# A change to a kernel

A Trainium2 kernel in raw Bass. Each change is traced through the code before it is run; then its result is given, and at the end why.

## The inputs

From the reference program:

~~~python
kernel_name = 'mk_macaron_d1_jaxref_r8_966a44'
_drawn_inputs = setup_inputs
def setup_inputs(seed: int=0):
    np.random.seed(seed)
    _w = jnp.asarray
    def _L0_attn_setup():
        import jax, jax.numpy as jnp
        import numpy as np
        HIDDEN = 256
        KEY_DIM = 256
        NUM_HEADS = 16
        EPS = 1e-05
        def rms_norm(x, w, eps=EPS):
            ms = jnp.mean(x * x, axis=-1, keepdims=True)
            return x * jax.lax.rsqrt(ms + eps) * w
        key = jax.random.key(seed)
        ks = jax.random.split(key, 6)
        bound = 1.0 / np.sqrt(HIDDEN)
        x = jax.random.normal(ks[0], (2, 256, HIDDEN), dtype=jnp.float32)
        rms_w = jnp.ones((HIDDEN,), dtype=jnp.float32)
        Wq = jax.random.uniform(ks[1], (HIDDEN, KEY_DIM), jnp.float32, -bound, bound)
        Wk = jax.random.uniform(ks[2], (HIDDEN, KEY_DIM), jnp.float32, -bound, bound)
        Wv = jax.random.uniform(ks[3], (HIDDEN, KEY_DIM), jnp.float32, -bound, bound)
        Wo = jax.random.uniform(ks[4], (KEY_DIM, HIDDEN), jnp.float32, -bound, bound)
        return {'x': x, 'rms_w': rms_w, 'Wq': Wq, 'Wk': Wk, 'Wv': Wv, 'Wo': Wo}
    _L0_attn_in = _L0_attn_setup()
    def _L0_ffn_setup():
        import jax, jax.numpy as jnp
        import numpy as np
        B, S, D, FF, E = (4, 256, 256, 1024, 2)
        key = jax.random.key(seed)
        k0, k1, k2, k3, k4 = jax.random.split(key, 5)
        s = 0.02
        return {'hidden_states': jax.random.normal(k0, (B, S, D), jnp.float32), 'gate_w': jax.random.normal(k1, (E, D), jnp.float32) * s, 'w_gate': jax.random.normal(k2, (E, FF, D), jnp.float32) * s, 'w_up': jax.random.normal(k3, (E, FF, D), jnp.float32) * s, 'w_down': jax.random.normal(k4, (E, D, FF), jnp.float32) * s}
    _L0_ffn_in = _L0_ffn_setup()
    _d = {'L0_attn_x': _L0_attn_in['x'], 'L0_attn_rms_w': _L0_attn_in['rms_w'], 'L0_attn_Wq': _L0_attn_in['Wq'], 'L0_attn_Wk': _L0_attn_in['Wk'], 'L0_attn_Wv': _L0_attn_in['Wv'], 'L0_attn_Wo': _L0_attn_in['Wo'], 'L0_ffn_gate_w': _L0_ffn_in['gate_w'], 'L0_ffn_w_gate': _L0_ffn_in['w_gate'], 'L0_ffn_w_up': _L0_ffn_in['w_up'], 'L0_ffn_w_down': _L0_ffn_in['w_down']}
    _x0 = _d['L0_attn_x']
    _d['L0_attn_x'] = jax.random.normal(jax.random.fold_in(jax.random.key(seed), 1), (8, 512, 256), dtype=_x0.dtype)
    del _x0
    return _d
def setup_inputs(seed=0):
    import zlib
    import numpy as np
    out = dict(_drawn_inputs(seed))
    spreads = {'L0_attn_rms_w': (1.0, 0.6)}
    factors = {'L0_attn_Wq': 8.0,
     'L0_attn_Wk': 8.0,
     'L0_attn_Wv': 2.836,
     'L0_attn_Wo': 2.777,
     'L0_ffn_gate_w': 5.196,
     'L0_ffn_w_gate': 3.817,
     'L0_ffn_w_up': 3.774,
     'L0_ffn_w_down': 3.773}
    for name, (base, spread) in spreads.items():
        noise = np.random.default_rng([zlib.crc32(name.encode()), seed]).standard_normal(out[name].shape)
        drawn = base * np.exp(spread * noise) if base else spread * noise
        out[name] = jnp.asarray(drawn.astype(out[name].dtype))
    for name, factor in factors.items():
        out[name] = (out[name] * factor).astype(out[name].dtype)
    return out
~~~

## The kernel

This version passes the check below. Parts that the changes do not touch are left out, as marked.

~~~python
from contextlib import ExitStack
import concourse.bass as bass
from concourse import mybir
F32 = mybir.dt.float32
F32R = mybir.dt.float32r
BF16 = mybir.dt.bfloat16
F16 = mybir.dt.float16
I32 = mybir.dt.int32
ALU = mybir.AluOpType
ACT = mybir.ActivationFunctionType
AX = mybir.AxisListType
P = 128
B, S, D = 8, 512, 256
E, FF = 2, 1024
H = 16
HD = D // H
T = S // P
KB = D // P
FB = FF // P
EPS = 1e-5
HUGE = 3e38
QPART = [0, 1, 0, 1]
KPART = [0, 0, 1, 1]
ROWS = HD * len(QPART)
MAX_ROWS = 3
MAX_AT_ROW = ROWS + 1
VW = 2 * HD + 1
HALVES = 2
HH = H // HALVES
GROUPS = 4
HG = H // GROUPS
PAIRS = HG // 2
ATTN_EXP = 5
MAX_SCALE = 2.0**15
TWO_SCALES = 2.0**113 * (1 + 0x7800 / 2**23)
WQ, WK, WV, WO = 0, D, 2 * D, 3 * D
QF = FB // 2
WE = 2 * 2 * KB * FF
DE = 2 * FB * D
XSCALE = 2.0**11
H_SCALE = 2.0**-54
PASSES = [[("first", 0)], [("first", 1)], [("first", 2), ("first", 3)], [("first", 4), ("first", 5)], [("second", 0)],
          [("second", 1)], [("first", 6)], [("first", 7), ("second", 2)], [("second", 3), ("second", 4)],
          [("second", 5)], [("second", 6)], [("second", 7)]]
ITEMS = [(n, i, what, b) for n, batches in enumerate(PASSES) for i, (what, b) in enumerate(batches)]
ITEM_OF = {(what, b): k for k, (n, i, what, b) in enumerate(ITEMS)}
SLOTS = [T * len(batches) + 1 for batches in PASSES]
ITEM_AT, SLOT_AT = [0], [0]
# ... lines 49 to 51 left out
UNITS = [(n, s, q) for n, slots in enumerate(SLOTS) for s in range(slots) for q in range(2)]
MAX_SLOTS = max(SLOTS)
PLACES = MAX_SLOTS * P
MAX_COUNT = 2**10
XBUFS = 6
ROUTES = 4
ONES_UNIT = 8
SPARE = [u for u, (n, s, q) in enumerate(UNITS)
         if q == 1 and n in (0, 1, len(PASSES) - 1) and (n, s) != (1, SLOTS[1] - 1)]
LAST_EARLY = max(u for u in SPARE if UNITS[u][0] < 2)
FIRST_LATE = min(u for u in SPARE if UNITS[u][0] >= 2)
S_FILLS = [[(0, 3, 0)], [(1, 3, 0)], [(0, 2, 0), (0, 0, 384)], [(1, 2, 0), (1, 0, 384)], [(0, 1, 0), (1, 1, 256)]]
ST_FILLS = [[(0, 0, 0)], [(1, 0, 0)], [(0, 1, 0), (0, 3, 384)], [(1, 1, 0), (1, 3, 384)], [(0, 2, 0), (1, 2, 256)]]
KINDS = len(S_FILLS)
FILLS = KINDS * PAIRS
PARTS = B * GROUPS
PROJ = [("q", 0), ("k", 0), ("v", 0), ("v", 1), ("q", 1), ("k", 1)]
NP = len(PROJ)
GU_PIECES, DOWN_PIECES = 8, 4
PIECES = GU_PIECES + DOWN_PIECES + KB
UNIT_POINTS = 6
SLOT_POINTS = 2 * UNIT_POINTS
PASS_AT = [SLOT_POINTS * at for at in SLOT_AT[:4]] + [336, 396, 462, 522, 630, 738, 798, 865]
PART_AT = 115
PART_POINTS = 21
FILL_POINTS = PART_POINTS / 10
LEAD = 33
PAIR_LAG = 9
NORM_AT = [-40, -39.5, -38.5, -36, -34, -32.4]
RESIDUAL_AT = -33
PROJ_AT = [-30.7, -28.2, -25.7, -23.2, -20.7, -18.2]
STORE_LAG = 1.0
QK_IN_AT = [-22, -16, -14, -14]
MAX_PARTS_AT = 21.5
ROW_MAX_AT = 24
SOFTMAX_AT = 31
PV_LAG = 3
OUT_AT = [122, 123.5, 125.5, 127.5]
ROUTE_STEPS = [("l_stats", 0, 0.0), ("l_stats", 1, 0.5), ("l_rstd", 0, 1.5), ("l_norm", 0, 4.0),
               ("l_split", 0, 6.0), ("l_dlogit", 0, 6.5), ("l_exp", 0, 10.5), ("l_prefix", 0, 11.0),
               ("l_pos", 0, 11.2), ("l_coef", 0, 13.0), ("l_scatter", 0, 14.5), ("l_load", 0, 19.0)]
START_AT = {("l_stats", 0): -60, ("l_stats", 1): -59.9, ("l_rstd", 0): -59.8, ("l_norm", 0): -59.7,
            ("l_split", 0): -59.6, ("l_dlogit", 0): -56.5, ("l_exp", 0): -56.4, ("l_prefix", 0): -55.9,
            ("l_pos", 0): -55.8, ("l_coef", 0): 20, ("l_scatter", 0): -55, ("l_load", 0): -54}
MAX_AT = [-59, -58, -57, -56, -55, -54, -53, -52, -51.2, -51, -46.8, -46.6]
SCALE_AT = [-50.5, 3.9, 23]
SPLIT_AT = [-50, -49, -48, -47, -46, 1.2, 2.2, 4, 5, 7, 13, 15, 26, 28]
def part_at(p, point):
    return PART_AT + PART_POINTS * p + point
def master():
    plan = []
    def put(at, *stage):
        plan.append((at, len(plan), stage))
    for u, (n, s, q) in enumerate(UNITS):
        p = PASS_AT[n] + SLOT_POINTS * s + UNIT_POINTS * q
        if s == 0 and q == 1:
            put(p, "flags", n)
        for kb in range(KB):
            put(p + kb, "gate", u, kb)
            put(p + 2 + kb, "up", u, kb)
            put(p + 10 + kb, "down", u, kb)
        put(p + 5.5, "h_split", u)
        if q:
            put(p + 11.3, "y_out", u // 2)
            put(p + 12.3, "y_store", u // 2)
    for k, (n, i, what, b) in enumerate(ITEMS):
        end = PASS_AT[n] + SLOT_POINTS * SLOTS[n] + 5.2 * i
        put(end + 8, "y_gather", k)
        put(end + 13, "x_update", k)
        at = PASS_AT[n] - LEAD - PAIR_LAG * (len(PASSES[n]) - 1 - i)
        if what == "second":
            at = max(at, part_at(GROUPS * b, OUT_AT[3] + 1))
        elif b >= 2:
            put(at - 8, "x_load", b)
        for stage, part, off in ROUTE_STEPS:
            if stage == "l_load":
                if i == len(PASSES[n]) - 1:
                    put(START_AT[stage, part] if n == 0 else at + off, stage, n)
            else:
                put(START_AT[stage, part] if n == 0 else at + off, stage, k, part)
    for w, at in enumerate(MAX_AT):
        put(at, "w_max", w)
    for k, at in enumerate(SCALE_AT):
# ... lines 135 to 138 left out
    for b in range(B):
        first = GROUPS * b
        norm = [("stats", b, 0), ("stats", b, 1), ("rstd", b), ("norm", b), ("transpose", b, "attn", 0),
                ("transpose", b, "attn", 1)]
        for where, stage in zip(NORM_AT, norm):
            put(part_at(first, where), *stage)
        put(part_at(first, RESIDUAL_AT), "residual", b)
        for m in range(NP):
            put(part_at(first, PROJ_AT[m]), "proj", b, m)
            put(part_at(first, PROJ_AT[m] + STORE_LAG), "qk_store", b, m)
        out = [("transpose", b, "o", 0), ("transpose", b, "o", 1), ("out_proj", b, 0), ("out_proj", b, 1)]
        for where, stage in zip(OUT_AT, out):
            put(part_at(first, where), *stage)
    for p in range(PARTS):
        put(part_at(p, QK_IN_AT[p % GROUPS]), "qk_in", p)
        for f in range(FILLS):
            put(part_at(p, f * FILL_POINTS), "scores", p, f)
            at = part_at(p, SOFTMAX_AT + (f + 0.5) * FILL_POINTS)
            put(at, "scores_t", p, f)
            put(at, "exp", p, f)
            put(at + FILL_POINTS, "p_lo", p, f)
            put(at + PV_LAG * FILL_POINTS - 0.2, "pv", p, f)
            if f % KINDS == KINDS - 1:
                put(at + PV_LAG * FILL_POINTS + 0.8, "o_norm", p, f // KINDS)
        put(part_at(p, MAX_PARTS_AT), "max_parts", p)
        put(part_at(p, ROW_MAX_AT), "row_max", p)
    return [stage for _, _, stage in sorted(plan)]
class Links:
    def __init__(self, eng, sem):
        self.eng, self.sem, self.n = eng, sem, 0
    def __call__(self, ins):
        self.n += 1
        ins.then_inc(self.sem, 1)
        self.eng.wait_ge(self.sem, self.n)
def macaron(nc, x, rms_w, gate_w, w_gate, w_up, w_down, w_attn, out):
    with ExitStack() as ctx:
        def sb(name, shape, dt):
            return ctx.enter_context(nc.sbuf_tensor(name, shape, dt))
        def bank(name):
            return ctx.enter_context(nc.psum_tensor(name, [P, S], F32))
        def sem(name):
            return ctx.enter_context(nc.semaphore(name))
        def sems(name, n):
            return [sem(f"{name}{i}") for i in range(n)]
        w16 = sb("w16", [P, E * WE], F16)
        wd16 = sb("wd16", [P, E * DE], F16)
        wa_hi = sb("wa_hi", [P, KB, 4 * D], F32R)
        wa_lo = sb("wa_lo", [P, KB, 4 * D], F32R)
        x_buf = [sb(f"x_buf{n}", [P, T, D], F32) for n in range(XBUFS)]
        o_buf = sb("o_buf", [P, T, D], F32)
        xn_f = sb("xn_f", [P, T, D], F32)
        xs = sb("xs", [P, T, 2, D], F16)
        x_t = [sb(f"x_t{n}", [P, 2 * KB * PLACES], F16) for n in range(2)]
        ys = [sb(f"ys{n}", [P, D], F32) for n in range(2)]
        yt = sb("yt", [P, T, D], F32)
        xt_hi = sb("xt_hi", [P, KB, S], F32R)
        xt_lo = sb("xt_lo", [P, KB, S], F32R)
        hid = sb("hid", [P, 2, S], F32)
        h_hi = sb("h_hi", [P, 2, S], F16)
        h_lo = sb("h_lo", [P, 2, S], BF16)
        qt = sb("qt", [P, H, S], F16)
        kt = sb("kt", [P, H, S], F16)
        v_parts = [sb(f"v_parts{n}", [P, T, H, VW], F16) for n in range(2)]
        area = sb("area", [P, 11 * S], F32)
        xn = area[:, 0:T * D].rearrange("p (i d) -> p i d", i=T)
        qk_parts = area[:, 2 * S:4 * S].bitcast(F16).rearrange("p (c r n) -> p c r n", c=2, r=2)
        p_f32 = area[:, 4 * S:7 * S].rearrange("p (r n) -> p r n", r=3)
        p_f16 = area[:, 7 * S:11 * S].bitcast(F16).rearrange("p (k r n) -> p k r n", k=2, r=4)
        p_hi, p_lo = p_f16[:, 0], p_f16[:, 1]
        ident = sb("ident", [P, P], F32)
# ... lines 209 to 213 left out
        w_diff = sb("w_diff", [P, D], F32)
        rms_col = sb("rms_col", [P, KB], F32)
        minus_half = sb("minus_half", [P, T], F32)
        junk = sb("junk", [P, D], BF16)
# ... lines 218 to 224 left out
        row_min = sb("row_min", [P, 2, HG, T], F32)
# ... lines 226 to 248 left out
        w_max1 = sb("w_max1", [P, 3], F32)
        wa_max = sb("wa_max", [P, KB], F32)
        rms_abs = sb("rms_abs", [P, KB], F32)
        w_top = sb("w_top", [1, 1], F32)
        w_exp = sb("w_exp", [1, 2], I32)
# ... lines 254 to 263 left out
        qk_scratch = nc.dram_tensor("qk_scratch", [2 * HALVES, 2, HH, HD, S], F16, kind="Internal").ap()
        max_scratch = nc.dram_tensor("max_scratch", [GROUPS, MAX_ROWS * HG * T, P], F16, kind="Internal").ap()
        x_sorted = [nc.dram_tensor(f"x_sorted{n}", [PLACES, 2 * D], F16, kind="Internal").ap() for n in range(2)]
        y_sorted = [nc.dram_tensor(f"y_sorted{n}", [PLACES, D], F32, kind="Internal").ap() for n in range(2)]
        w_in = sems("w_in", PIECES)
        small_in, x_in, x_out = sem("small_in"), sems("x_in", B), sems("x_out", B)
        max_saved, max_in = sem("max_saved"), sem("max_in")
        qk_saved, qk_loaded = sems("qk_saved", HALVES), sems("qk_loaded", GROUPS)
        zeroed, scattered, xt_loaded = sems("zeroed", 2), sem("scattered"), sem("xt_loaded")
        y_saved, gathered = sems("y_saved", 2), sem("gathered")
        const_ready, ones_ready, diff_ready = sem("const_ready"), sem("ones_ready"), sem("diff_ready")
        zero_ready, v_ones_ready = sem("zero_ready"), sem("v_ones_ready")
        w_sum_done, w_max_done, w_top_done, w_two_done, w_scale_done = (
            sem("w_sum_done"), sem("w_max_done"), sem("w_top_done"), sem("w_two_done"), sem("w_scale_done"))
        w_two_out = sem("w_two_out")
        w_hi_done, w_ready = sem("w_hi_done"), sem("w_ready")
        l_stats, l_rstd, l_xn, l_hi, l_lo = sem("l_stats"), sem("l_rstd"), sem("l_xn"), sem("l_hi"), sem("l_lo")
        l_dlogit, l_exp, l_prefix, l_pos = sem("l_dlogit"), sem("l_exp"), sem("l_prefix"), sem("l_pos")
        stats_done, rstd_done, res_scale_done = sem("stats_done"), sem("rstd_done"), sem("res_scale_done")
# ... lines 283 to 286 left out
        h_hi_done, h_lo_done = sem("h_hi_done"), sem("h_lo_done")
        down_done, y_copied, x_updated = sem("down_done"), sem("y_copied"), sem("x_updated")
        proj_done, part1_done, part2_done = sem("proj_done"), sem("part1_done"), sem("part2_done")
        s_done, max_done, max_parts_done, mt_done, max_rows_done = (
# ... lines 291 to 296 left out
        def flat(ap):
            return ap.rearrange("p a b -> p (a b)")
        def w_at(kind, part, kb, f):
            return ((kind * 2 + part) * KB + kb) * FF + f
        def wd_at(part, f):
            return (part * FB + f) * D
# ... lines 303 to 323 left out
        halves = (range(T // 2), range(T // 2, T))
        def x_of(b):
            return x_buf[b % XBUFS]
        sets = {st[1:3]: n for n, st in enumerate([st for st in order if st[0] == "transpose" and st[3] == 0])}
        free, last = {}, None
        for st in order:
# ... lines 330 to 337 left out
        def lo_of(f):
            if f % KINDS == KINDS - 1:
                return lo_pool_done, f // KINDS + 1
            return lo_done, f - f // KINDS + 1
        def y_stores(n, parity):
            return 16 * ((SLOT_AT[n + 1] + 1 - parity) // 2)
        def gate_bank(u):
            return ps_s if u in SPARE else ps_g
        def up_bank(u):
            return ps_st if u in SPARE else ps_u
        def bank_user(u):
            same = [v for v in range(max(u - 2, 0), u) if (v in SPARE) == (u in SPARE)]
            return same[-1] if same else None
        def x_t_of(n):
            return x_t[n % 2][:, 0:2 * KB * P * SLOTS[n]].rearrange("p (c t) -> p c t", c=2 * KB)
        block = ctx.enter_context(nc.Block())
        @block.sync
        def _(sp):
            def batch_view(ap, b):
                return ap[b].rearrange("(i p) d -> p i d", p=P)
            sp.dma_start(x_of(0)[:], batch_view(x, 0)).then_inc(x_in[0], 16)
            sp.dma_start(o_buf[:, 0:E, :], gate_w.partition_broadcast(P)).then_inc(small_in, 16)
            sp.dma_start(rms_col[:], rms_w).then_inc(small_in, 16)
            def zero(n, blocks):
                for i in blocks:
                    sp.dma_start(x_sorted[n][i * P:(i + 1) * P, :], yt[:, 0, :].bitcast(F16)).then_inc(zeroed[n], 16)
            for w in range(PIECES):
                sp.dma_start(stage[w], raw[w]).then_inc(w_in[w], 16)
                if w == GU_PIECES // 2 - 1:
                    sp.wait_ge(zero_ready, 1)
                    zero(0, range(SLOTS[0]))
                elif w == GU_PIECES + DOWN_PIECES - 1:
                    sp.dma_start(x_of(1)[:], batch_view(x, 1)).then_inc(x_in[1], 16)
            for st in order:
                what = st[0]
                if what == "x_load":
                    b = st[1]
                    if b >= XBUFS:
                        sp.wait_ge(x_out[b - XBUFS], 16)
                    elif b >= 3:
                        sp.wait_ge(w_ready, PIECES)
                    sp.dma_start(x_of(b)[:], batch_view(x, b)).then_inc(x_in[b], 16)
                elif what == "l_load":
                    n = st[1]
                    sp.wait_ge(scattered, 64 * ITEM_AT[n + 1])
                    if n >= 2:
                        sp.wait_ge(u_done, 2 * SLOT_AT[n - 1])
                    sp.dma_start_transpose(x_t_of(n), x_sorted[n % 2][0:P * SLOTS[n], :]).then_inc(xt_loaded, 16)
                    if n == 0:
                        zero(1, range(MAX_SLOTS))
                        zero(0, range(SLOTS[0], MAX_SLOTS))
                elif what == "x_update" and ITEMS[st[1]][2] == "second":
                    k = st[1]
                    b = ITEMS[k][3]
                    sp.wait_ge(x_updated, k + 1)
                    sp.dma_start(batch_view(out, b), x_of(b)[:]).then_inc(x_out[b], 16)
                elif what == "qk_store" and PROJ[st[2]][0] != "v":
                    b, m = st[1:]
                    kind, g = PROJ[m]
                    c = "qk".index(kind)
                    sp.wait_ge(part2_done, NP * b + m + 1)
                    sp.dma_start(qk_scratch[2 * g + c].rearrange("r h d t -> (h d) r t"),
                                 qk_parts[:, c]).then_inc(qk_saved[g], 16)
                elif what == "qk_in":
                    p = st[1]
                    b, r = p // GROUPS, p % GROUPS
                    g = r * HALVES // GROUPS
                    sp.wait_ge(qk_saved[g], 32 * (b + 1))
                    if b == 0:
                        sp.wait_ge(ones_ready, 1)
                    else:
                        sp.wait_ge(st_done, FILLS * (p - GROUPS + 1))
                    to = slice(HG * r, HG * r + HG)
                    of = slice(HG * r - HH * g, HG * r - HH * g + HG)
                    for n in range(len(QPART)):
                        rows = slice(HD * n, HD * n + HD)
                        sp.dma_start(qt[rows, to, :], qk_scratch[2 * g, QPART[n], of].rearrange(
                            "h d t -> d h t")).then_inc(qk_loaded[r], 16)
                        sp.dma_start(kt[rows, to, :], qk_scratch[2 * g + 1, KPART[n], of].rearrange(
                            "h d t -> d h t")).then_inc(qk_loaded[r], 16)
                elif what == "row_max":
                    p = st[1]
                    g = p % GROUPS
                    heads = slice(HG * g, HG * g + HG)
                    sp.wait_ge(max_rows_done, p + 1)
                    sp.dma_start(max_scratch[g], max_rows[:]).then_inc(max_saved, 16)
                    sp.wait_ge(max_saved, 16 * (p + 1))
                    sp.dma_start(qt[MAX_AT_ROW:MAX_AT_ROW + MAX_ROWS, heads].rearrange("r h t -> r (h t)"),
                                 max_scratch[g].rearrange("(r n) s -> r (n s)", r=MAX_ROWS)).then_inc(max_in, 16)
            for b in range(B):
                sp.wait_ge(x_out[b], 16)
        @block.gpsimd
        def _(pool):
            link = Links(pool, pool_link)
            pool.memset(yt[:, 0, :], 0.0).then_inc(zero_ready, 1)
            link(pool.memset(ident[:], 0.0))
            link(pool.affine_select(out=ident[:], in_=ident[:], compare_op=ALU.not_equal, fill=1.0,
                                    base=0, pattern=[[-1, P]], channel_multiplier=1))
            link(pool.memset(ones[:], 1.0))
            link(pool.affine_select(out=upper[:], in_=ones[:], compare_op=ALU.is_ge, fill=0.0,
                                    base=-1, pattern=[[1, P]], channel_multiplier=-1))
            for n in range(2):
                link(pool.iota(from_top_i[:], pattern=[[-P, T]], base=P * (T * (n + 1) + 1) - 1, channel_multiplier=-1))
                link(pool.tensor_copy(from_top[n][:], from_top_i[:]))
# ... lines 442 to 452 left out
            for st in order:
# ... lines 454 to 468 left out
                elif what == "l_scatter":
# ... lines 470 to 473 left out
                    if p == 0:
                        pool.wait_ge(zeroed[0], 16 * SLOTS[0])
                    elif p < 3:
                        pool.wait_ge(zeroed[p % 2], 16 * MAX_SLOTS)
                    if p >= 2:
                        pool.wait_ge(xt_loaded, 16 * (p - 1))
                    for i in range(T):
                        pool.indirect_dma_start(
                            x_sorted[p % 2], bass.IndirectOffsetOnAxis(ap=place[n % ROUTES][:, i:i + 1], axis=0),
                            xs[:, i].rearrange("p a d -> p (a d)"), None).then_inc(scattered, 16)
                elif what == "y_gather":
                    n = st[1]
                    p = ITEMS[n][0]
                    for parity in range(2):
                        pool.wait_ge(y_saved[parity], y_stores(p, parity))
                    if n:
                        pool.wait_ge(x_updated, n)
                    else:
                        for parity in range(2):
                            pool.wait_ge(zeroed[parity], 16 * MAX_SLOTS)
                    for i in range(T):
                        pool.indirect_dma_start(
                            yt[:, i, :], None, y_sorted[p % 2][0:P * SLOTS[p], :],
                            bass.IndirectOffsetOnAxis(ap=place[n % ROUTES][:, i:i + 1], axis=0)
                        ).then_inc(gathered, 16)
                elif what == "rstd":
                    b = st[1]
                    pool.wait_ge(stats_done, b + 1)
                    mean, var = mean_var[:, :, 0], mean_var[:, :, 1]
                    pool.tensor_scalar(tmp_pool[:, 1, :], var, 1.0 + EPS, EPS * EPS, ALU.mult, ALU.add)
                    pool.tensor_scalar(tmp_pool[:, 0, :], var, EPS, None, ALU.add)
                    link(pool.tensor_scalar(minus_mean[:], mean, -1.0, None, ALU.mult))
                    link(pool.tensor_tensor(scales[:, 1], tmp_pool[:, 1], minus_half[:], ALU.pow))
                    pool.tensor_tensor(shifts[:, 1], scales[:, 1], minus_mean[:], ALU.mult).then_inc(rstd_done, 1)
                    link(pool.tensor_tensor(scales[:, 0], tmp_pool[:, 0], minus_half[:], ALU.pow))
                    pool.tensor_tensor(shifts[:, 0], scales[:, 0], minus_mean[:], ALU.mult)
                    pool.tensor_scalar(res_scale[:], scales[:, 0], 1.0, None,
                                       ALU.add).then_inc(res_scale_done, 1)
                elif what == "ones":
# ... lines 513 to 517 left out
                elif what == "h_split":
                    u = st[1]
                    pool.wait_ge(h_hi_done, u + 1)
                    for c in (slice(0, S // 2), slice(S // 2, S)):
                        pool.tensor_tensor(h_lo[:, u % 2, c], hid[:, u % 2, c], h_hi[:, u % 2, c],
                                           ALU.subtract).then_inc(h_lo_done, 1)
                elif what == "p_lo" and st[2] % KINDS == KINDS - 1:
# ... lines 525 to 529 left out
        def _(act):
            for st in order:
# ... lines 532 to 551 left out
                elif what == "l_norm":
                    n = st[1]
                    act.wait_ge(l_rstd, n + 1)
                    if n:
                        act.wait_ge(l_lo, n)
                        act.wait_ge(l_dlogit, n)
                    src = x_of(ITEMS[n][3])
                    for i in range(T):
                        ins = act.activation(xn_f[:, i, :], src[:, i, :], ACT.Identity,
# ... lines 561 to 563 left out
                    n = st[1]
                    act.wait_ge(l_xn, n + 1)
                    if n:
                        act.wait_ge(scattered, 64 * n)
                    act.activation(xs[:, :, 0, :], xn_f[:], ACT.Copy).then_inc(l_hi, 1)
                elif what == "l_exp":
                    n = st[1]
                    act.wait_ge(l_dlogit, n + 1)
                    act.activation(e_abs[:], neg_abs[:], ACT.Exp, scale=1.0 / XSCALE).then_inc(l_exp, 1)
                elif what == "gate" and st[2] == KB - 1:
                    u = st[1]
                    act.wait_ge(g_done, u + 1)
                    if u == 0:
                        act.wait_ge(w_scale_done, 1)
                        act.wait_ge(w_sum_done, DOWN_PIECES)
                    if u >= 2:
                        act.wait_ge(h_lo_done, 2 * u - 2)
                    act.activation(hid[:, u % 2, :], gate_bank(u)[:], ACT.Tanh, scale=g_scale[:]).then_inc(tanh_done, 1)
                elif what == "h_split":
                    u = st[1]
                    act.wait_ge(h_done, u + 1)
                    if u >= 2:
                        act.wait_ge(down_done, u - 1)
                    act.activation(h_hi[:, u % 2], hid[:, u % 2, :], ACT.Copy).then_inc(h_hi_done, 1)
                elif what == "y_out":
                    g = st[1]
                    act.wait_ge(down_done, 2 * g + 2)
                    if g >= 2:
                        act.wait_ge(y_saved[g % 2], 16 * (g // 2))
                    act.activation(ys[g % 2][:], ps_y[:, 0:D], ACT.Copy).then_inc(y_copied, 1)
                elif what == "y_store":
                    g = st[1]
                    n, s, _ = UNITS[2 * g]
                    act.wait_ge(y_copied, g + 1)
                    if s == 0 and n >= 2:
                        act.wait_ge(gathered, 64 * ITEM_AT[n - 1])
                    act.dma_start(y_sorted[n % 2][s * P:(s + 1) * P, :], ys[g % 2][:]).then_inc(y_saved[g % 2], 16)
                elif what == "norm":
                    b = st[1]
                    act.wait_ge(rstd_done, b + 1)
                    if b:
                        act.wait_ge(t_done, 2 * sets[b - 1, "attn"] + 2)
                    else:
                        act.wait_ge(w_ready, GU_PIECES + DOWN_PIECES)
                    for i in range(T):
                        ins = act.activation(xn[:, i, :], x_of(b)[:, i, :], ACT.Identity,
                                             bias=shifts[:, 1, i:i + 1], scale=scales[:, 1, i:i + 1])
                    ins.then_inc(xn_ready, 1)
# ... lines 612 to 619 left out
                elif what == "proj":
# ... lines 621 to 623 left out
                    if kind == "v":
                        if b == 0:
                            act.wait_ge(v_ones_ready, 2)
                        if b >= 2:
                            act.wait_ge(pv_done, GROUPS * FILLS * (b - 1))
                        act.activation(v_parts[b % 2][:, 2 * g:2 * g + 2, :, 0:HD],
                                       ps_m[:].rearrange("p (i h d) -> p i h d", i=2, h=H),
# ... lines 631 to 656 left out
        def _(dve):
# ... lines 658 to 661 left out
            for st in order:
# ... lines 663 to 742 left out
                elif what == "l_dlogit":
# ... lines 744 to 753 left out
                    p, i = ITEMS[n][0:2]
                    dve.tensor_scalar(sel0[i][:, 0:T], dlogit[:], 0.0, None, ALU.is_ge)
                    dve.scalar_tensor_tensor(out=high_place[:], in0=dlogit[:], scalar=0.0,
                                             in1=from_top[len(PASSES[p]) - 1 - i][:], op0=ALU.is_lt, op1=ALU.mult)
                    dve.scalar_tensor_tensor(out=neg_abs[:], in0=dlogit[:], scalar=-1.0, in1=dlogit[:],
                                             op0=ALU.mult, op1=ALU.min).then_inc(l_dlogit, 1)
                elif what == "l_pos":
                    n = st[1]
                    r = n % ROUTES
                    dve.wait_ge(l_dlogit, n + 1)
                    dve.wait_ge(l_prefix, n + 1)
                    if n >= ROUTES:
                        dve.wait_ge(gathered, 64 * (n - ROUTES + 1))
                    p, i = ITEMS[n][0:2]
                    ins = dve.tensor_tensor(place[r][:], high_place[:], ps_m[:, 0:T], ALU.add)
                    if i == len(PASSES[p]) - 1:
                        ins = dve.tensor_copy(low_count[p % 3][:], ps_m[0:1, T:T + 1])
                    ins.then_inc(l_pos, 1)
                elif what == "l_coef":
                    n = st[1]
                    r = n % ROUTES
                    dve.wait_ge(l_exp, n + 1)
                    link(dve.tensor_scalar(prob[:], e_abs[:], 1.0, y_scale[:], ALU.add, ALU.mult))
                    link(dve.reciprocal(coef[r][:], prob[:]))
                elif what == "x_update":
                    n = st[1]
                    b = ITEMS[n][3]
                    dve.wait_ge(gathered, 64 * (n + 1))
                    for i in range(T):
                        ins = dve.scalar_tensor_tensor(out=x_of(b)[:, i, :], in0=yt[:, i, :],
                                                       scalar=coef[n % ROUTES][:, i:i + 1], in1=x_of(b)[:, i, :],
                                                       op0=ALU.mult, op1=ALU.add)
                    ins.then_inc(x_updated, 1)
                elif what == "up" and st[2] == KB - 1:
                    u = st[1]
                    h = hid[:, u % 2, :]
                    dve.wait_ge(tanh_done, u + 1)
                    dve.scalar_tensor_tensor(out=h, in0=h, scalar=1.0, in1=gate_bank(u)[:], op0=ALU.add,
                                             op1=ALU.mult).then_inc(gated, 1)
                    dve.wait_ge(gated, u + 1)
                    dve.wait_ge(u_done, u + 1)
                    dve.scalar_tensor_tensor(out=h, in0=h, scalar=H_SCALE, in1=up_bank(u)[:], op0=ALU.mult,
                                             op1=ALU.mult).then_inc(h_done, 1)
                elif what == "stats":
                    b, part = st[1:]
                    if part == 0:
                        dve.wait_ge(x_updated, ITEM_OF["first", b] + 1)
                    for i in halves[part]:
                        ins = dve.bn_stats(bn6[:, i, :], x_of(b)[:, i, :])
                    if part:
                        link(ins)
# ... lines 805 to 831 left out
                        ins = dve.tensor_tensor(v_parts[b % 2][:, 2 * g:2 * g + 2, :, HD:2 * HD],
                                                ps_m[:].rearrange("p (i h d) -> p i h d", i=2, h=H),
                                                v_parts[b % 2][:, 2 * g:2 * g + 2, :, 0:HD], ALU.subtract)
                    else:
                        c = "qk".index(kind)
                        ins = dve.scalar_tensor_tensor(out=qk_parts[:, c, 1, :], in0=ps_m[:],
                                                       scalar=-1.0 if kind == "q" else 1.0, in1=qk_parts[:, c, 0, :],
                                                       op0=ALU.mult, op1=ALU.subtract)
                    ins.then_inc(part2_done, 1)
                elif what == "scores":
                    p, f = st[1:]
                    dve.wait_ge(s_done, FILLS * p + f + 1)
                    h = 2 * (f // KINDS)
                    minima = row_min[:, p % 2, h:h + 2]
                    if f % KINDS == KINDS - 1:
                        ins = dve.tensor_reduce(minima[:, :, 1], ps_s[:].rearrange("p (h n) -> p h n", h=2),
                                                AX.X, ALU.min)
                    else:
                        for hh, i, at in S_FILLS[f % KINDS]:
                            ins = dve.tensor_reduce(minima[:, hh, i:i + 1], ps_s[:, at:at + P * (i + 1)],
                                                    AX.X, ALU.min)
                    ins.then_inc(max_done, 1)
                elif what == "max_parts":
                    p = st[1]
                    dve.wait_ge(max_done, FILLS * (p + 1))
                    if p:
                        dve.wait_ge(mt_done, p)
                    minima = row_min[:, p % 2].rearrange("p h i -> p (h i)")
                    link(dve.tensor_scalar(max_parts[:, 0, :], minima, -1.0 / MAX_SCALE, None, ALU.mult))
                    link(dve.scalar_tensor_tensor(out=max_rest[:], in0=minima, scalar=-1.0 / MAX_SCALE, in1=max_parts[:, 0, :],
                                                  op0=ALU.mult, op1=ALU.subtract))
                    link(dve.tensor_copy(max_parts[:, 1, :], max_rest[:]))
                    dve.tensor_tensor(max_parts[:, 2, :], max_rest[:], max_parts[:, 1, :],
                                      ALU.subtract).then_inc(max_parts_done, 1)
                elif what == "p_lo" and st[2] % KINDS < KINDS - 1:
                    f = FILLS * st[1] + st[2]
                    dve.wait_ge(exp_done, f + 1)
# ... lines 869 to 886 left out
                elif what == "out_proj":
                    b, g = st[1:]
                    dve.wait_ge(wo_done, 2 * b + g + 1)
                    dve.tensor_tensor(flat(x_of(b)[:, 2 * g:2 * g + 2, :]), ps_m[:],
                                      flat(x_of(b)[:, 2 * g:2 * g + 2, :]), ALU.add).then_inc(x_c_ready, 1)
        @block.tensor
        def _(pe):
            def three(out_ap, a, b, first, last, check=True):
                n = len(a)
                for i in range(n):
                    (a_hi, a_lo), (b_hi, b_lo) = a[i], b[i]
                    for j, (l, r) in enumerate(((a_hi, b_hi), (a_hi, b_lo), (a_lo, b_hi))):
                        ins = pe.matmul(out_ap, l, r, start=first and i == 0 and j == 0,
                                        stop=last and i == n - 1 and j == 2, skip_group_check=not check)
                return ins
            count, expert = {}, {}
            def gate_up(u, kind, part, kb, f):
                n, s, _ = UNITS[u]
                at = w_at(kind, part, kb, f * P)
                if s in (0, SLOTS[n] - 1):
                    at += WE * (s > 0)
                    return w16[:, at:at + P]
                return w16[:, bass.ds(expert[n, s] + at, P)]
            def down(u, part, f):
                n, s, _ = UNITS[u]
                at = wd_at(part, f)
                if s in (0, SLOTS[n] - 1):
                    at += DE * (s > 0)
                    return wd16[:, at:at + D]
                return wd16[:, bass.ds(expert[n, s] // 2 + at, D)]
            for st in order:
# ... lines 918 to 944 left out
                elif what in ("gate", "up"):
# ... lines 946 to 950 left out
                    if kb == 0:
                        if u == 0:
                            pe.wait_ge(w_ready, KB * (kind + 1))
                        elif u == 2:
                            pe.wait_ge(w_ready, GU_PIECES)
                        if s == 0 and q == 0 and what == "gate":
                            pe.wait_ge(xt_loaded, 16 * (n + 1))
                            pe.wait_ge(l_pos, ITEM_AT[n + 1])
                        if bank_user(u) is not None:
                            pe.wait_ge(gated if what == "gate" else h_done, bank_user(u) + 1)
                        elif u == FIRST_LATE:
                            pe.wait_ge(*((max_done, FILLS * PARTS) if what == "gate" else (exp_done, FILLS * PARTS)))
                    tokens = slice(s * P, (s + 1) * P)
                    x_hi, x_lo = x_t_of(n)[:, kb, tokens], x_t_of(n)[:, KB + kb, tokens]
# ... lines 965 to 971 left out
                    if kb == KB - 1:
                        ins.then_inc(g_done if what == "gate" else u_done, 1)
                elif what == "down":
                    u, part = st[1:]
# ... lines 976 to 992 left out
                elif what == "transpose":
                    b, kind, kb = st[1:]
                    if kb == 0:
                        if kind == "o":
                            pe.wait_ge(o_normed, GROUPS * PAIRS * (b + 1))
                        else:
                            pe.wait_ge(xn_ready, b + 1)
# ... lines 1000 to 1022 left out
                elif what == "scores":
                    p, f = st[1:]
                    if f == 0:
                        pe.wait_ge(qk_loaded[p % GROUPS], 128 * (p // GROUPS + 1))
                    if FILLS * p + f:
                        pe.wait_ge(max_done, FILLS * p + f)
# ... lines 1029 to 1089 left out
def kernel(L0_attn_x, L0_attn_rms_w, L0_attn_Wq, L0_attn_Wk, L0_attn_Wv, L0_attn_Wo, L0_ffn_gate_w,
# ... lines 1091 to 1094 left out
    def rows(w):
        w = np.asarray(w)
        w = w.reshape(*w.shape[:-2], w.shape[-2] // P, P, w.shape[-1])
        return np.ascontiguousarray(np.moveaxis(w, -2, 0))
# ... lines 1099 to 1109 left out
    args = [nc.dram_tensor(n, a.shape, mybir.dt.from_np(a.dtype), kind="ExternalInput").ap()
            for n, a in arrays.items()]
    args.append(nc.dram_tensor("out", (B, S, D), F32, kind="ExternalOutput").ap())
# ... lines 1113 to 1116 left out
~~~

## The check

Each version is built for the chip and then run in the instruction-level simulator with its race detector on. The run must end, and the outputs must be finite and agree with the reference within bounds. A version can fail by a data race, a semaphore race, a deadlock, NaN or inf, wrong values, a read of memory that it has not written, or a refusal by the build. The simulator fills memory that was never written with NaN and refuses most reads of bytes that still belong to an earlier tile. The race detector takes semaphore waits and drains, with what follows from them, as order. Queue order serves between TensorE's matmuls and transposes, except in the row-tile case below; on another engine it does not order a compute instruction's write after an earlier compute instruction's read, whatever the distance. It also counts as data races, when nothing orders them, two engines on one PSUM bank and 32-partition quadrant, reads included; two matmuls from different row tiles of one tiling mode into one bank and quadrant; and two Pool instructions in which different Q7 cores both read or both write the same 16 partitions, the cores being counted from each operand's start partition. A wait on an engine's compute instruction covers its earlier compute instructions. Most reads of SBUF or PSUM bytes last written under another tensor's name are refused, padding included.

## Change 1, to the kernel above

~~~diff
--- before.py
+++ after.py
@@ -86,6 +86,12 @@
 ROW_MAX_AT = 24
 SOFTMAX_AT = 31
 PV_LAG = 3
+ROW_MIN_LAG = 0.0
+HID_LAG = 0.0
+TANH_LAG = 0.0
+EXP_LAG = 0.0
+GATHER_LAG = 8
+UPDATE_LAG = 13
 OUT_AT = [122, 123.5, 125.5, 127.5]
 ROUTE_STEPS = [("l_stats", 0, 0.0), ("l_stats", 1, 0.5), ("l_rstd", 0, 1.5), ("l_norm", 0, 4.0),
                ("l_split", 0, 6.0), ("l_dlogit", 0, 6.5), ("l_exp", 0, 10.5), ("l_prefix", 0, 11.0),
@@ -110,14 +116,19 @@
             put(p + kb, "gate", u, kb)
             put(p + 2 + kb, "up", u, kb)
             put(p + 10 + kb, "down", u, kb)
+        put(p + 1 + TANH_LAG, "tanh", u)
+        put(p + 3 + HID_LAG, "hid", u)
         put(p + 5.5, "h_split", u)
         if q:
             put(p + 11.3, "y_out", u // 2)
             put(p + 12.3, "y_store", u // 2)
     for k, (n, i, what, b) in enumerate(ITEMS):
         end = PASS_AT[n] + SLOT_POINTS * SLOTS[n] + 5.2 * i
-        put(end + 8, "y_gather", k)
-        put(end + 13, "x_update", k)
+        put(end + GATHER_LAG, "y_gather", k)
+        at = end + UPDATE_LAG
+        if what == "first":
+            at = min(at, part_at(GROUPS * b, NORM_AT[0]) - 1)
+        put(at, "x_update", k)
         at = PASS_AT[n] - LEAD - PAIR_LAG * (len(PASSES[n]) - 1 - i)
         if what == "second":
             at = max(at, part_at(GROUPS * b, OUT_AT[3] + 1))
@@ -153,9 +164,10 @@
         put(part_at(p, QK_IN_AT[p % GROUPS]), "qk_in", p)
         for f in range(FILLS):
             put(part_at(p, f * FILL_POINTS), "scores", p, f)
+            put(part_at(p, f * FILL_POINTS) + ROW_MIN_LAG, "row_min", p, f)
             at = part_at(p, SOFTMAX_AT + (f + 0.5) * FILL_POINTS)
             put(at, "scores_t", p, f)
-            put(at, "exp", p, f)
+            put(at + EXP_LAG, "exp", p, f)
             put(at + FILL_POINTS, "p_lo", p, f)
             put(at + PV_LAG * FILL_POINTS - 0.2, "pv", p, f)
             if f % KINDS == KINDS - 1:
@@ -190,7 +202,7 @@
         xs = sb("xs", [P, T, 2, D], F16)
         x_t = [sb(f"x_t{n}", [P, 2 * KB * PLACES], F16) for n in range(2)]
         ys = [sb(f"ys{n}", [P, D], F32) for n in range(2)]
-        yt = sb("yt", [P, T, D], F32)
+        yt = [sb(f"yt{n}", [P, T, D], F32) for n in range(2)]
         xt_hi = sb("xt_hi", [P, KB, S], F32R)
         xt_lo = sb("xt_lo", [P, KB, S], F32R)
         hid = sb("hid", [P, 2, S], F32)
@@ -360,7 +372,7 @@
             sp.dma_start(rms_col[:], rms_w).then_inc(small_in, 16)
             def zero(n, blocks):
                 for i in blocks:
-                    sp.dma_start(x_sorted[n][i * P:(i + 1) * P, :], yt[:, 0, :].bitcast(F16)).then_inc(zeroed[n], 16)
+                    sp.dma_start(x_sorted[n][i * P:(i + 1) * P, :], yt[0][:, 0, :].bitcast(F16)).then_inc(zeroed[n], 16)
             for w in range(PIECES):
                 sp.dma_start(stage[w], raw[w]).then_inc(w_in[w], 16)
                 if w == GU_PIECES // 2 - 1:
@@ -429,7 +441,7 @@
         @block.gpsimd
         def _(pool):
             link = Links(pool, pool_link)
-            pool.memset(yt[:, 0, :], 0.0).then_inc(zero_ready, 1)
+            pool.memset(yt[0][:, 0, :], 0.0).then_inc(zero_ready, 1)
             link(pool.memset(ident[:], 0.0))
             link(pool.affine_select(out=ident[:], in_=ident[:], compare_op=ALU.not_equal, fill=1.0,
                                     base=0, pattern=[[-1, P]], channel_multiplier=1))
@@ -486,14 +498,14 @@
                     p = ITEMS[n][0]
                     for parity in range(2):
                         pool.wait_ge(y_saved[parity], y_stores(p, parity))
-                    if n:
-                        pool.wait_ge(x_updated, n)
-                    else:
+                    if n >= 2:
+                        pool.wait_ge(x_updated, n - 1)
+                    elif n == 0:
                         for parity in range(2):
                             pool.wait_ge(zeroed[parity], 16 * MAX_SLOTS)
                     for i in range(T):
                         pool.indirect_dma_start(
-                            yt[:, i, :], None, y_sorted[p % 2][0:P * SLOTS[p], :],
+                            yt[n % 2][:, i, :], None, y_sorted[p % 2][0:P * SLOTS[p], :],
                             bass.IndirectOffsetOnAxis(ap=place[n % ROUTES][:, i:i + 1], axis=0)
                         ).then_inc(gathered, 16)
                 elif what == "rstd":
@@ -570,7 +582,7 @@
                     n = st[1]
                     act.wait_ge(l_dlogit, n + 1)
                     act.activation(e_abs[:], neg_abs[:], ACT.Exp, scale=1.0 / XSCALE).then_inc(l_exp, 1)
-                elif what == "gate" and st[2] == KB - 1:
+                elif what == "tanh":
                     u = st[1]
                     act.wait_ge(g_done, u + 1)
                     if u == 0:
@@ -780,11 +792,11 @@
                     b = ITEMS[n][3]
                     dve.wait_ge(gathered, 64 * (n + 1))
                     for i in range(T):
-                        ins = dve.scalar_tensor_tensor(out=x_of(b)[:, i, :], in0=yt[:, i, :],
+                        ins = dve.scalar_tensor_tensor(out=x_of(b)[:, i, :], in0=yt[n % 2][:, i, :],
                                                        scalar=coef[n % ROUTES][:, i:i + 1], in1=x_of(b)[:, i, :],
                                                        op0=ALU.mult, op1=ALU.add)
                     ins.then_inc(x_updated, 1)
-                elif what == "up" and st[2] == KB - 1:
+                elif what == "hid":
                     u = st[1]
                     h = hid[:, u % 2, :]
                     dve.wait_ge(tanh_done, u + 1)
@@ -838,7 +850,7 @@
                                                        scalar=-1.0 if kind == "q" else 1.0, in1=qk_parts[:, c, 0, :],
                                                        op0=ALU.mult, op1=ALU.subtract)
                     ins.then_inc(part2_done, 1)
-                elif what == "scores":
+                elif what == "row_min":
                     p, f = st[1:]
                     dve.wait_ge(s_done, FILLS * p + f + 1)
                     h = 2 * (f // KINDS)
~~~

### Trace

**Step 1. Hunks in order.**
- Constants `ROW_MIN_LAG`, `HID_LAG`, `TANH_LAG`, `EXP_LAG` are 0.0; `GATHER_LAG` is 8 and `UPDATE_LAG` 13.
- `master` gains stages `tanh` and `hid` per unit and `row_min` per fill. A `min` is applied to `x_update` for "first" items.
- `yt` becomes two tensors `yt0`, `yt1`, each [128, 4, 256] F32.
- `zero` and the pool memset use `yt[0]`.
- `y_gather` waits `x_updated >= n - 1` for n >= 2 and does not wait on it for n = 1. It writes `yt[n % 2]`.
- ACT's tanh, DVE's two hid instructions and DVE's row minima move to the new stage names.
- `x_update` reads `yt[n % 2]`.

**Step 2. Do the new stages change an engine's order?** `tanh` is put at p + 1, the place of `gate` with kb = 1, and is appended after it. The sort key is (at, len(plan)), so it follows that gate. `hid` at p + 3 equals `up` kb = 1 at p + 2 + 1 and also follows it. `row_min` follows `scores` of the same fill at the same point. Adding 0.0 to `exp` moves nothing. ACT waits `g_done`, DVE waits `tanh_done`, `u_done` and `s_done`, all as before. Other stages at exactly the same point could only interleave with independent `put` sequences: the unit loop is one block, so within it tanh u stands directly behind that unit's gates and hid u directly behind its ups. Dispatches for stages on unprinted lines cannot be inspected, but the new names match none of the printed branches by accident. This closes by the sort key.

**Step 3. Does the `min` bind?** `part_at(GROUPS * b, -40) - 1` is 74 + 84b.
- b = 0: 60 + 13 = 73 against 74.
- b = 1: 133 against 158.
- b = 2: pass 2 starts at 120 with 9 slots, end 228, so 241 against 242.
- b = 3: 246.2 against 326.
- b = 4: 349 against 410; b = 5: 354.2 against 494.
- b = 6: 535 against 578; b = 7: 643 against 662.

It never binds, so `x_update` keeps its place. The later `at = PASS_AT[n] - LEAD ...` reassigns `at` before the routing uses it.

**Step 4. Are the two `yt` buffers safe as data?** Gather n writes `yt[n % 2]`, last read by update n - 2, whose increment makes `x_updated` n - 1. The wait `pool.wait_ge(x_updated, n - 1)` covers that. For n = 0 the zeroing DMAs read `yt[0]`, and both `zeroed` waits remain. For n = 1 `yt[1]` has no earlier user. All four i of `yt[n % 2]` are written by the gather before the update reads them. The data itself is closed by these waits.

**Step 5. Does `gathered` still count unambiguously?** Update n waits `gathered >= 64 * (n + 1)`. Before, gather n waited for update n - 1, so gather n - 1 had landed. Take items 2 and 3, both in pass 2: gather 2 stands at 236, update 2 at 241, gather 3 at 241.2. Gather 3 waits `x_updated >= 2`, meaning updates 0 and 1, and the same `y_saved` totals. The printed pool stage between them, `h_split` at 239.5, follows the `hid` at 237, which is ahead of update 2 on DVE. `l_pos` for item 6 and the `y_store` waits on `gathered` from pass 3 on stand later.

So gather 3's four DMAs can be in flight with gather 2's. Update 2's wait for 192 can then be met partly by gather 3's increments. The Trainium skill's DMA page warns of exactly this for two in-flight DMAs on one semaphore, and says that one queue does not order completions. Pool lines 454 to 468 are left out, so an extra order there is not visible. This is a semaphore race on the printed lines, if the version gets to run. Items 4 and 5 have the same form: gathers at 344 and 349.2.

For item 1, `h_split` stages between 68 and 128 depend on DVE work behind update 0, so that pair is ordered.

**Step 6. Does the second `yt` fit?** It adds 4 * 256 * 4 = 4096 bytes per partition. The printed tensors, after the change, in bytes per partition:
- `w16` 32768, `wd16` 16384, `wa_hi` + `wa_lo` 16384: 65536.
- `x_buf` 6 * 4096 = 24576: 90112.
- `o_buf`, `xn_f` 8192, `xs` 4096: 102400.
- `x_t`: PLACES = 9 * 128 = 1152, 4 * 1152 * 2 = 9216, twice 18432: 120832.
- `ys` 2048: 122880.
- `yt` twice 8192: 131072.
- `xt_hi`, `xt_lo` 8192: 139264.
- `hid` 4096, `h_hi` 2048, `h_lo` 2048: 147456.
- `qt`, `kt` 32768: 180224.
- `v_parts`: 4 * 16 * 33 * 2 = 4224, twice 8448: 188672.
- `area` 11 * 512 * 4 = 22528: 211200.
- `ident` 512: 211712; `w_diff` 1024: 212736; `junk` 512: 213248.

`rms_col`, `minus_half` and `row_min` add 8 + 16 + 128, giving 213400, without padding and without the left-out tensors such as `ones`, `upper`, `place` and `max_rows`.

The Trainium skill's SBUF page gives 224 KiB active less 16 KiB of descriptor scratch: 229376 - 16384 = 212992. The printed tensors alone pass that by 408 bytes. Before the change they came to 209304, leaving 3688 bytes for the hidden small tensors, which agrees with a passing build. The line that constructs `nc` is left out, so a smaller scratch cannot be excluded; the kernel's pool indirect DMAs do need scratch.

**Step 7. Do allocation lifetimes recover space?** Every `sb(...)` goes through `ctx.enter_context`, so all tensors live until the `ExitStack` closes. Nothing is released before `yt1` is allocated or after it. `area` already aliases its sub-views, and its single 22528 was counted once. No recovery appears.

**Step 8. Weighing.** The space overrun comes first, since allocation precedes any simulation and depends on no schedule. The mixed increments on `gathered` are second and would be the failure if the allocator had more room than 208 KiB. The reordering by stage names and the `yt` data reuse are closed. The forecast is that the build refuses the kernel for lack of SBUF space.

Verdict before the run: the build refuses it (chance of passing: 6 in 100).

### Result

The version failed with a semaphore race.

~~~text
SemaphoreRace: DVE (I-6430) waits for semaphore $145 gathered >= 192, which can be met by Pool (I-1057) (incremented it to 144), Pool (I-1060) (incremented it to 160), Pool (I-1063) (incremented it to 176), Pool (I-1066) (incremented it to 192) and also by Pool (I-1060) (incremented it to 160), Pool (I-1063) (incremented it to 176), Pool (I-1066) (incremented it to 192), Pool (I-1075) (incremented it to 208): on hardware the wait may pass after either.
~~~

## Trying a fix

Step 5 found this: update 2 waits for `gathered` at 64 * 3 = 192. Pool I-1057 to I-1066 are gather 2. I-1075 belongs to gather 3 and can stand in for I-1057. Gather n needs gather n - 1 landed, while keeping both `yt` buffers; every `gathered` wait benefits.

~~~diff
--- before.py
+++ after.py
@@ -499,4 +499,6 @@
                     for parity in range(2):
                         pool.wait_ge(y_saved[parity], y_stores(p, parity))
+                    if n:
+                        pool.wait_ge(gathered, 64 * n)
                     if n >= 2:
                         pool.wait_ge(x_updated, n - 1)
~~~

Gather n's increments now follow a wait that needs all 64 * n earlier ones, so the waits of `x_update`, `l_pos` and `y_store` at multiples of 64 are unambiguous. Gather n still need not wait for update n - 1. No deadlock arises, since gather n - 1 was issued earlier by Pool. No space or semaphore is added. The remaining risk is an order on a left-out line that used to come through the older `x_updated` wait. Chance of passing: 88 in 100.

The patched version passed the check.

The run confirms that `pool.wait_ge(gathered, 64 * n)` removes the race in the check; the patched version was not run on a chip. It cures the fault but adds more order than needed: two gathers no longer overlap. The sentence "Gather n needs gather n - 1 landed" is false: one semaphore per `yt` buffer would also do, with the `x_updated` wait kept and each wait on `gathered` rewritten for the two counts.

## Why change 1 failed

The rule that decides the case is the check's own, and the Trainium skill's DMA page supports it: a cumulative count does not tell which DMAs have completed when a DMA that the wait does not count can be in flight with those that it counts. An increment that a wait does not count, but that can stand in for one that it counts, is safe only if it is ordered after the wait or after the increments that the wait counts, and gather 3's were ordered after neither. The four DMAs of one gather may share the semaphore, because update n waits for all four. Before the change, `pool.wait_ge(x_updated, n)` kept gather n behind update n - 1's full wait. A chip is harmed: update 2 could read rows of `yt[0]` that have not landed.

The trace in hindsight. Step 5 reached the real cause. Step 6 went wrong, and step 8 ranked it first: "The printed tensors alone pass that by 408 bytes." The tensors that it lists do sum to 213400 bytes, but it missed five printed ones, `w_max1`, `wa_max`, `rms_abs`, `w_top` and `w_exp`, of 40 bytes together, so the excess over its figure is 448 bytes, and its total before the change, 209304, is short by the same 40. Above all it took 212992 bytes as a hard limit.

The SBUF page gives "≈208 KiB usable", and step 6 itself noted that a smaller scratch could not be excluded. The failing version built and ran, and the patched version keeps both `yt` tensors, so this build accepts more than that figure. Here the page's 208 KiB and the result disagree; no printed line explains the difference.

Step 8 then set an overrun of 0.2 percent against an approximate limit above a fault that the printed waits showed, with only an order in the left-out pool lines 454 to 468 unseen. Comparing `64 * (n + 1)` with the weakened `x_updated` wait, and finding no other printed order between update 2's wait and gather 3, was enough for a forecast of a semaphore race. The agreement of the 3688 spare bytes with a passing build proved nothing about the limit.

Step 4 is right that the `x_updated` wait protects the reuse of each buffer, but its sentence "All four i of `yt[n % 2]` are written by the gather before the update reads them" is false for update 2, since that order rests on the very `gathered` wait that gather 3 can fill. Its closing sentence, "The data itself is closed by these waits", is false for the same reason.

To carry over. When a change double-buffers a DMA destination by relaxing the wait before the next DMA, check whether both DMAs still increment one semaphore. A cumulative wait for the earlier one can then be met by the later one, unless the later increments are ordered after that wait or after the increments that it counts. Do not rank a few hundred bytes over an approximate space limit above such a fault.
